# A change to a kernel

A Trainium2 kernel in raw Bass. Each change is traced through the code before it is run; then its result is given, and at the end why.

## The inputs

From the reference program:

~~~python
kernel_name = 'mk_macaron_d1_jaxref_r4_a3cb0b'
~~~

The reference program's inputs, by name, type and shape:

~~~text
L0_attn_x: float32 [2, 2048, 256]
L0_attn_Wq: float32 [256, 256]
L0_attn_bq: float32 [256]
L0_attn_Wk: float32 [256, 1024]
L0_attn_bk: float32 [1024]
L0_attn_Wv: float32 [256, 1024]
L0_attn_bv: float32 [1024]
L0_attn_Wo: float32 [1024, 256]
L0_attn_bo: float32 [256]
L0_attn_Wc: float32 [16, 64]
L0_ffn_W_r: float32 [256, 256]
L0_ffn_W_k: float32 [256, 256]
L0_ffn_W_v: float32 [256, 256]
L0_ffn_mu_r: float32 [256]
L0_ffn_mu_k: float32 [256]
~~~

## The kernel

This version passes the check below. Parts that the changes do not touch are left out, as marked.

~~~python
import concourse.bass as bass
from concourse import mybir
from contextlib import ExitStack
def macaron_block(nc, x, out, ffn_wr, ffn_wk, ffn_wv, mu_r, mu_k, wq, bq, wk_t, bk, wc_t, wv, bv, wo, bo,
                  qk_scratch, shift_scratch, den_scratch, rden_scratch):
    fp32, bf16, i32 = mybir.dt.float32, mybir.dt.bfloat16, mybir.dt.int32
    ALU, ACT, AX = mybir.AluOpType, mybir.ActivationFunctionType, mybir.AxisListType
    P = 128
    C = wq.shape[2]
    BATCH = qk_scratch.shape[0]
    T = x.shape[0] // BATCH
    KT = C // P
    CH = 512
    NCH = T // CH
    BPC = CH // P
    NBLK = T // P
    HEADS, LAT = 16, 64
    HD = C // HEADS
    PAIRS = HEADS // 2
    SLOTS = 6
    QROWS = SLOTS * HD + 1
    SCALE = LAT ** -0.5
    EPS = 1e-5
    SAFE = 35.0 / SCALE
    MARGIN = 1.01
    MASKED = -3.0e38
    UNITS = []
# ... lines 28 to 30 left out
    NU = len(UNITS)
    FIRST = [u for u in range(NU) if u == 0 or UNITS[u - 1][0] != UNITS[u][0]]
    LAST = [u for u in range(NU) if u == NU - 1 or UNITS[u + 1][0] != UNITS[u][0]]
    DIAG = [sum(UNITS[v][3] for v in range(u)) for u in range(NU)]
    NDIAG = NCH * BPC
    NP_BUF = 4
    PV_LAG = 3
    GROUPS = NCH // 2
    assert NU % NP_BUF == 0 and NU % 2 == 0
    ctx = ExitStack()
    with ctx:
        def sb(name, shape, dt=fp32):
            return ctx.enter_context(nc.sbuf_tensor(name, shape, dt))
        def sem(name):
            return ctx.enter_context(nc.semaphore(name))
# ... lines 46 to 57 left out
        tri = sb("tri", [P, P])
# ... lines 59 to 64 left out
        flag = sb("flag", [1, 1], i32)
        qs = [sb(f"qs{i}", [P, 2, T], bf16) for i in range(2)]
        ks = [sb(f"ks{i}", [P, 2, T], bf16) for i in range(2)]
        vb = [sb(f"vb{i}", [P, NBLK, P]) for i in range(2)]
        probs = [sb(f"probs{i}", [P, 2, CH]) for i in range(NP_BUF)]
# ... lines 70 to 73 left out
        def view(t, k, n, shape):
            flat = t[:].rearrange("p a b -> p (a b)")[:, 2 * k:2 * (k + n)].bitcast(fp32)
            return flat.rearrange("p (a b) -> p a b", a=shape[0])
        W = CH * KT
# ... lines 78 to 95 left out
        pa, pb, pc, pd = (ctx.enter_context(nc.psum_tensor(n, [P, 2, CH], fp32)) for n in ("pa", "pb", "pc", "pd"))
        scores = [pa, pb]
        banks = [t[:, i, :] for t in (pa, pb, pc, pd) for i in range(2)]
# ... lines 99 to 101 left out
        out_stored = [sem(f"out_stored{c}") for c in range(NCH)]
# ... lines 103 to 105 left out
        xnt_made, xnt_copied = sem("xnt_made"), sem("xnt_copied")
        mixed = sem("mixed")
        gate_made, gate_ready = sem("gate_made"), sem("gate_ready")
        k_made, k_relu, kact_ready = sem("k_made"), sem("k_relu"), sem("kact_ready")
        ffn_made, ffn_read, ffn_added = sem("ffn_made"), sem("ffn_read"), sem("ffn_added")
# ... lines 111 to 113 left out
        q_saved, k_saved = sem("q_saved"), sem("k_saved")
# ... lines 115 to 117 left out
        over_ready, over_counted, flag_ready = sem("over_ready"), sem("over_counted"), sem("flag_ready")
        pair_loaded = [sem(f"pair_loaded{i}") for i in range(2)]
# ... lines 120 to 122 left out
        den_sent, den_back, rden_made, rden_sent, rden_back = (
            sem("den_sent"), sem("den_back"), sem("rden_made"), sem("rden_sent"), sem("rden_back"))
        y_scaled, bo_added, o_made, o_added = sem("y_scaled"), sem("bo_added"), sem("o_made"), sem("o_added")
        g_loaded, g_scored, g_read, g_max, g_sent = (
            sem("g_loaded"), sem("g_scored"), sem("g_read"), sem("g_max"), sem("g_sent"))
        LN_TURNS, FFN_TURNS, VT = 3 * NCH, 2 * NCH, BPC * 2
        def ln(b, st, c):
            return b * LN_TURNS + (st * NCH + c)
        def ff(b, w, c):
            return b * FFN_TURNS + (w * NCH + c)
        def wait_alone(eng, s, count):
            eng.wait_ge(s, count)
            eng.sem_inc(waited, 1)
        block = ctx.enter_context(nc.Block())
        @block.sync
        def _(sp):
            sp.dma_start(wk_raw, wk_t).then_inc(wk_loaded, 16)
            sp.dma_start(b_k_raw[:], bk).then_inc(wk_loaded, 16)
            sp.wait_ge(wc_zeroed, 1)
            for i in range(2):
                sp.dma_start(wc_pair[i * LAT:(i + 1) * LAT, i * HD:(i + 1) * HD], wc_t).then_inc(wc_loaded, 16)
            for dst, src in ((w_r, ffn_wr), (w_k, ffn_wk), (w_v, ffn_wv), (mur, mu_r), (muk, mu_k), (w_q, wq),
                             (b_q, bq), (w_val, wv), (w_o, wo)):
                sp.dma_start(dst[:], src).then_inc(w_loaded, 16)
            sp.dma_start(b_val[:], bv.to_broadcast([P, HEADS * LAT])).then_inc(w_loaded, 16)
            sp.dma_start(b_o[:], bo.to_broadcast([P, C])).then_inc(w_loaded, 16)
            def load_pair(b, p, par):
                def head_rows_of(what, part):
                    src = qk_scratch[b, what, part, bass.ds(p * (2 * HD), 2 * HD), :]
                    return src.rearrange("(h d) t -> d h t", h=2)
                for s, (qp, kp) in enumerate(((0, 0), (0, 1), (0, 2), (1, 0), (1, 1), (2, 0))):
                    sp.dma_start(qs[par][s * HD:(s + 1) * HD, :, :], head_rows_of(0, qp)).then_inc(pair_loaded[par], 16)
                    sp.dma_start(ks[par][s * HD:(s + 1) * HD, :, :], head_rows_of(1, kp)).then_inc(pair_loaded[par], 16)
                src = shift_scratch[b, bass.ds(p * 2, 2), :].rearrange("(o h) t -> o h t", o=1)
                sp.dma_start(qs[par][QROWS - 1:QROWS, :, :], src).then_inc(pair_loaded[par], 16)
                sp.dma_start(vb[par][:].rearrange("p a b -> p (a b)"),
                             slots[:, bass.ds(p, 1), :].rearrange("p o n -> p (o n)")).then_inc(pair_loaded[par], 16)
            def reciprocals(n):
                for g in range(GROUPS):
                    sp.wait_ge(den_copied, n * GROUPS + (2 + g + 1))
                    sp.dma_start(den_scratch[g], den[0:P:32, g, :]).then_inc(den_sent, 16)
                sp.wait_ge(den_sent, n * (16 * GROUPS) + 16 * GROUPS)
                sp.dma_start(den_c[:], den_scratch.rearrange("g r (a c) -> (g r a) c", c=2 * T // P)).then_inc(den_back, 16)
                sp.wait_ge(rden_made, n + 1)
                sp.dma_start(rden_scratch.rearrange("g r (a c) -> (g r a) c", c=2 * T // P), rden_c[:]).then_inc(rden_sent, 16)
                sp.wait_ge(rden_sent, n * 16 + 16)
                sp.wait_ge(y_scaled, n)
                for h in range(2):
                    src = rden_scratch.rearrange("g (c h) n -> h (g c) n", h=2)[h:h + 1]
                    sp.dma_start(rden[h * LAT:(h + 1) * LAT, :, :],
                                 src.to_broadcast([LAT, NCH, CH])).then_inc(rden_back, 16)
            with sp.Fori(0, BATCH) as b:
                for c in range(NCH):
                    sp.wait_ge(out_stored[c], b * 16)
                    if c == 0:
                        pass
                    rows = x[bass.ds(b * T + c * CH, CH), :].rearrange("(n p) c -> p n c", p=P)
                    sp.dma_start(x_sb[:, c * BPC:(c + 1) * BPC, :], rows).then_inc(x_loaded[c], 16)
                for c in range(NCH):
                    for what, parts, split, saved in ((0, q_parts, q_split, q_saved), (1, k_parts, k_split, k_saved)):
                        sp.wait_ge(split, b * NCH + (c + 1))
                        dst = qk_scratch[b, what, :, :, c * CH:(c + 1) * CH].rearrange("s (f p) t -> p (s f) t", p=P)
                        sp.dma_start(dst, parts.rearrange("p s f t -> p (s f) t")).then_inc(saved, 16)
                sp.wait_ge(shift_ready, b + 1)
                sp.dma_start(shift_scratch[b], shift).then_inc(shift_saved, 16)
                wait_alone(sp, q_saved, b * (16 * NCH) + 16 * NCH)
                wait_alone(sp, k_saved, b * (16 * NCH) + 16 * NCH)
                wait_alone(sp, shift_saved, b * 16 + 16)
                wait_alone(sp, v_stored, b * (NCH * VT) + NCH * VT)
                wait_alone(sp, valued, b * (PAIRS * NU) + NP_BUF)
                for par in range(2):
                    load_pair(b, par, par)
                with sp.Fori(0, PAIRS // 2) as pp:
                    for par in range(2):
# ... lines 197 to 203 left out
                for c in range(NCH):
                    sp.wait_ge(ffn_added, ff(b, 1, c) + 1)
                    rows = out[bass.ds(b * T + c * CH, CH), :].rearrange("(n p) c -> p n c", p=P)
                    sp.dma_start(rows, x_sb[:, c * BPC:(c + 1) * BPC, :]).then_inc(out_stored[c], 16)
            for c in range(NCH):
                sp.wait_ge(out_stored[c], 16 * BATCH)
            sp.wait_ge(rden_back, 32 * PAIRS * BATCH)
        @block.tensor
        def _(pe):
            mm = nc.tensor.matmul
            def transposes(b, st, c):
                pe.wait_ge(xn_ready, ln(b, st, c) + 1)
                pe.wait_ge(xnt_copied, ln(b, st, c))
                if st == 2 and c == 0:
                    pe.wait_ge(o_added, b * NBLK + (NBLK - 6))
                for ft in range(KT):
                    for i in range(BPC):
                        last = nc.tensor.transpose(pa[:, ft, i * P:(i + 1) * P], xn[c % 2][:, i, ft * P:(ft + 1) * P],
                                                   ident[:])
                last.then_inc(xnt_made, 1)
            def ffn(b, w):
                st = 2 * w
                transposes(b, st, 0)
                for c in range(NCH):
                    pe.wait_ge(mixed, ff(b, w, c) + 1)
                    pe.wait_ge(gate_ready, ff(b, w, c))
                    if w == 1 and c == 0:
                        pe.wait_ge(o_added, b * NBLK + (NBLK - 2))
                    for i in range(BPC):
                        for kt in range(KT):
                            last = mm(pc[:, i // 2, (i % 2) * C:(i % 2 + 1) * C], x_r[c % 2][:, kt, i * P:(i + 1) * P],
                                      w_r[:, kt, :], start=kt == 0, stop=kt == KT - 1)
                    last.then_inc(gate_made, 1)
                    pe.wait_ge(k_relu, ff(b, w, c))
                    for mt in range(KT):
                        for kt in range(KT):
                            last = mm(pb[:, mt, :], w_k[:, kt, mt * P:(mt + 1) * P], x_k[c % 2][:, kt, :],
                                      start=kt == 0, stop=kt == KT - 1)
                    last.then_inc(k_made, 1)
                    if c + 1 < NCH:
                        transposes(b, st, c + 1)
                    pe.wait_ge(kact_ready, ff(b, w, c) + 1)
                    pe.wait_ge(ffn_read, ff(b, w, c))
                    if w == 1 and c == 0:
                        pe.wait_ge(o_added, b * NBLK + NBLK)
                    for i in range(BPC):
                        for kt in range(KT):
                            last = mm(pd[:, i // 2, (i % 2) * C:(i % 2 + 1) * C], kact[c % 2][:, kt, i * P:(i + 1) * P],
                                      w_v[:, kt, :], start=kt == 0, stop=kt == KT - 1)
                    last.then_inc(ffn_made, 1)
            def projections(b):
                transposes(b, 1, 0)
                for c in range(NCH):
                    turn = b * NCH + c
                    pe.wait_ge(xnt_copied, ln(b, 1, c) + 1)
                    if c == 0:
                        pe.wait_ge(k_relu, ff(b, 0, NCH - 1) + 1)
                        pe.wait_ge(gate_ready, ff(b, 0, NCH - 1) + 1)
                        pe.wait_ge(ffn_read, ff(b, 0, NCH - 1) + 1)
                    else:
                        pe.wait_ge(norms_read, turn)
                    xt = xnt[c % 2][:, :, 1:CH + 1]
                    for dst, wt, made in ((pb, w_q, q_made), (pc, w_kc, kp_made)):
                        if dst is pc and c > 0:
                            pe.wait_ge(kp_copied, turn)
                        for mt in range(KT):
                            for kt in range(KT):
                                last = mm(dst[:, mt, :], wt[:, kt, mt * P:(mt + 1) * P], xt[:, kt, :],
                                          start=kt == 0, stop=kt == KT - 1)
                        last.then_inc(made, 1)
                    for i in range(VT):
                        if i == VT // 2 and c + 1 < NCH:
                            transposes(b, 1, c + 1)
                        if c > 0 or i > 1:
                            pe.wait_ge(v_stored, turn * VT + (i - 1))
                        blk, half = i // 2, i % 2
                        for kt in range(KT):
                            last = mm(pd[:, i % 2, :], xt[:, kt, blk * P:(blk + 1) * P],
                                      w_val[:, kt, half * CH:(half + 1) * CH], start=kt == 0, stop=kt == KT - 1)
                        last.then_inc(v_made, 1)
                    pe.wait_ge(squares, turn * 2 + 2)
                    for what in range(2):
                        for ft in range(KT):
                            last = mm(pb[0:HEADS, what, :], head_rows[:, ft, :], sq[what][:, ft, :],
                                      start=ft == 0, stop=ft == KT - 1)
                    last.then_inc(norms_made, 1)
                pe.wait_ge(over_ready, b + 1)
                wait_alone(pe, norms_read, (b + 1) * NCH)
                mm(pb[0:1, 0, 0:1], over[:], ones[0:HEADS, 0:1], start=True, stop=True).then_inc(over_counted, 1)
            def score(n, par, u):
                c, j, off, _ = UNITS[u]
                pe.wait_ge(exped, n * NU + (u + 1))
                for h in range(2):
                    last = mm(scores[u % 2][:, h, off:], ks[par][0:QROWS, h, j * P:(j + 1) * P],
                              qs[par][0:QROWS, h, c * CH + off:(c + 1) * CH], start=True, stop=True)
                last.then_inc(scored, 1)
# ... lines 300 to 311 left out
            def denominators(n, g):
                last_unit = LAST[2 * g + 1]
                pe.wait_ge(summed, n * NU + (last_unit + NP_BUF + 1))
                pe.wait_ge(den_copied, n * GROUPS + (g + 1))
                for r in range(4):
                    last = mm(pd[32 * r:32 * (r + 1), g, :], ones[:], acc[2 * g + r // 2][:, r % 2, :],
                              start=True, stop=True)
                last.then_inc(den_made, 1)
# ... lines 320 to 337 left out
            with pe.Fori(0, BATCH) as b:
                ffn(b, 0)
                projections(b)
                wait_alone(pe, ones_rows, b * 2 + 2)
                with pe.Fori(0, PAIRS // 2) as pp:
                    n0 = b * PAIRS + pp * 2
                    for s in range(2 * NU + PV_LAG):
                        if s < 2 * NU:
                            par, u = divmod(s, NU)
                            if u == 0:
                                pe.wait_ge(pair_loaded[par], (b * (PAIRS // 2) + pp) * (16 * 14) + 16 * 14)
                            score(n0 + par, par, u)
                        v = s - PV_LAG
# ... lines 351 to 356 left out
                for half in range(2):
                    for p in range(PAIRS):
                        if half == 0:
                            pe.wait_ge(y_scaled, b * PAIRS + (p + 1))
                        for j in range(8):
                            blk = half * 8 + j
                            if p == 0 and half == 1:
                                pe.wait_ge(o_added, b * NBLK + (j + 1))
                            if p == 0 and half == 0 and j == 0:
                                pe.wait_ge(exped, (b + 1) * (PAIRS * NU) + 2)
                                pe.wait_ge(y_copied, (b + 1) * (PAIRS * NCH) + 2)
                                pe.wait_ge(den_copied, (b + 1) * (PAIRS * GROUPS) + 2)
                            last = mm(banks[j][:, 0:C], slots[:, p, blk * P:(blk + 1) * P], w_o[:, p, :],
                                      start=p == 0, stop=p == PAIRS - 1)
# ... lines 371 to 374 left out
        def _(act):
            A = nc.scalar.activation
            def copy_xnt(b, st, c):
                act.wait_ge(xnt_made, ln(b, st, c) + 1)
                if st != 1:
                    act.wait_ge(mixed, ff(b, st // 2, c))
                elif c < 2:
                    act.wait_ge(mixed, ff(b, 1, 0))
                else:
                    act.wait_ge(v_made, (b * NCH + (c - 1)) * VT)
                A(xnt[c % 2][:, :, 1:CH + 1], pa[:], ACT.Copy).then_inc(xnt_copied, 1)
            def ffn(b, w):
                copy_xnt(b, 2 * w, 0)
                for c in range(NCH):
                    act.wait_ge(gate_made, ff(b, w, c) + 1)
                    if c >= 2:
                        act.wait_ge(ffn_read, ff(b, w, c - 1))
                    A(gate[c % 2].rearrange("p (a b) c -> p a (b c)", a=2), pc[:], ACT.Sigmoid).then_inc(gate_ready, 1)
                    act.wait_ge(k_made, ff(b, w, c) + 1)
                    if c >= 2:
                        act.wait_ge(ffn_made, ff(b, w, c - 1))
                    A(kact[c % 2][:], pb[:], ACT.Relu).then_inc(k_relu, 1)
                    act.wait_ge(k_relu, ff(b, w, c) + 1)
                    A(kact[c % 2][:], kact[c % 2][:], ACT.Square).then_inc(kact_ready, 1)
                    if c + 1 < NCH:
                        copy_xnt(b, 2 * w, c + 1)
            act.sem_inc(exped, 2)
            act.sem_inc(y_copied, 2)
            act.sem_inc(den_copied, 2)
            act.wait_ge(kc_done, 1)
            A(w_kc[:], pa[:, :, 0:C], ACT.Copy).then_inc(kc_copied, 1)
            A(b_kc[:], pb[:, 0, 0:KT], ACT.Copy).then_inc(kc_copied, 1)
            act.wait_ge(w_loaded, 16 * 11)
            act.wait_ge(kc_copied, 2)
            with act.Fori(0, BATCH) as b:
                ffn(b, 0)
                copy_xnt(b, 1, 0)
                for c in range(NCH):
                    turn = b * NCH + c
                    for what, (src, dst, bias, made, copied) in enumerate(((pb, qf, b_q, q_made, q_copied),
                                                                           (pc, kf, b_kc, kp_made, kp_copied))):
                        act.wait_ge(made, turn + 1)
                        if c > 0:
                            act.wait_ge((q_split, k_split)[what], turn)
                        for mt in range(KT):
                            last = A(dst[:, mt, :], src[:, mt, :], ACT.Identity, bias=bias[:, mt:mt + 1])
                        last.then_inc(copied, 1)
                    if c > 0:
                        act.wait_ge(norms_made, turn)
                    for what, (src, copied) in enumerate(((qf, q_copied), (kf, kp_copied))):
                        act.wait_ge(copied, turn + 1)
                        A(sq[what], src, ACT.Square).then_inc(squares, 1)
                    if c + 1 < NCH:
                        copy_xnt(b, 1, c + 1)
                act.wait_ge(bound_inputs, b + 1)
                A(qnorm, qnorm, ACT.Sqrt, scale=kmax[:, 0:1]).then_inc(bound_ready, 1)
                with act.Fori(0, PAIRS // 2) as pp:
                    n0 = b * PAIRS + pp * 2
                    def y_copy(v, c):
                        n, par = n0 + v // NU, v // NU
                        act.wait_ge(valued, n * NU + (LAST[c] + NP_BUF + 1))
                        dst = slots[:, bass.ds(pp * 2 + par, 1), c * CH:(c + 1) * CH].rearrange("p o n -> p (o n)")
                        A(dst, pc[:, c % 2, :], ACT.Copy).then_inc(y_copied, 1)
                    def den_copy(v, g):
                        n = n0 + v // NU
                        act.wait_ge(den_made, n * GROUPS + (g + GROUPS + 1))
                        act.wait_ge(den_sent, n * (16 * GROUPS))
                        A(den[:, g, :], pd[:, g, :], ACT.Copy).then_inc(den_copied, 1)
                    for s in range(2 * NU + 1):
                        if s < 2 * NU:
                            par, u = divmod(s, NU)
                            n, off = n0 + par, UNITS[u][2]
                            act.wait_ge(scored, n * NU + (u + 1))
                            act.wait_ge(valued, n * NU + (u + 1))
                            act.wait_ge(summed, n * NU + (u + 1))
                            A(probs[u % NP_BUF][:, :, off:], scores[u % 2][:, :, off:], ACT.Exp,
                              scale=SCALE).then_inc(exped, 1)
# ... lines 452 to 459 left out
        def _(pool):
            g = nc.gpsimd
            g.memset(wc_pair[:], 0.0).then_inc(wc_zeroed, 1)
            g.memset(ident[:], 0.0).then_inc(pool_step, 1)
            g.memset(ones[:], 1.0).then_inc(consts_set, 1)
            g.memset(eps_half[:], -0.5).then_inc(pool_step, 1)
            g.memset(head_rows[:], 1.0).then_inc(pool_step, 1)
            g.memset(tri[:], 0.0).then_inc(pool_step, 1)
            pool.wait_ge(pool_step, 4)
            g.affine_select(out=ident[:], in_=ident[:], compare_op=ALU.not_equal, fill=1.0, base=0,
                            pattern=[[-1, P]], channel_multiplier=1).then_inc(ident_set, 1)
            g.affine_select(out=tri[:], in_=tri[:], compare_op=ALU.is_ge, fill=MASKED, base=0,
                            pattern=[[-1, P]], channel_multiplier=1).then_inc(consts_set, 1)
            hr = head_rows[:]
            g.affine_select(out=hr, in_=hr, compare_op=ALU.is_ge, fill=0.0, base=0,
                            pattern=[[P, KT], [-HD, HEADS]], channel_multiplier=1).then_inc(pool_step, 1)
            pool.wait_ge(pool_step, 5)
            g.affine_select(out=hr, in_=hr, compare_op=ALU.is_ge, fill=0.0, base=HD - 1,
                            pattern=[[-P, KT], [HD, HEADS]], channel_multiplier=-1).then_inc(consts_set, 1)
            def ln_power(b, st, c):
                turn = ln(b, st, c)
                wait_alone(pool, stats_ready, turn + 1)
                g.tensor_scalar(rstd[:, c % 2, :], mv[:, c % 2, :, 1], EPS, None, ALU.add).then_inc(pool_step, 1)
                pool.wait_ge(pool_step, turn + 6)
                g.tensor_tensor(rstd[:, c % 2, :], rstd[:, c % 2, :], eps_half[:], ALU.pow).then_inc(rstd_ready, 1)
            with pool.Fori(0, BATCH) as b:
                for st in range(2):
                    for c in range(NCH):
                        ln_power(b, st, c)
                pool.wait_ge(xn_ready, ln(b, 1, NCH - 1) + 1)
                pool.wait_ge(w_loaded, 16 * 11)
                for i in range(NBLK):
                    g.tensor_tensor(x_sb[:, i, :], x_sb[:, i, :], b_o[:], ALU.add).then_inc(bo_added, 1)
                def scale_y(n, p):
                    pool.wait_ge(rden_back, n * 32 + 32)
                    pool.wait_ge(y_copied, n * NCH + (NCH + 2))
                    y = slots[:, bass.ds(p, 1), :].rearrange("p o n -> p (o n)")
                    g.tensor_tensor(y, y, rden[:].rearrange("p a b -> p (a b)"), ALU.mult).then_inc(y_scaled, 1)
                with pool.Fori(0, PAIRS // 2) as pp:
                    n0 = b * PAIRS + pp * 2
                    for par in range(2):
                        for u, (c, j, off, diag) in enumerate(UNITS):
                            if diag:
                                wait_alone(pool, exped, (n0 + par) * NU + (u + 3))
                                tile = probs[u % NP_BUF][:, :, off:off + P]
                                g.affine_select(out=tile, in_=tile, compare_op=ALU.is_ge, fill=0.0, base=0,
                                                pattern=[[0, 2], [1, P]], channel_multiplier=-1).then_inc(masked, 1)
                            if u == LAST[2]:
                                if par == 0:
                                    with pool.If(pp > 0):
                                        before = nc.s_assert_within(
                                            pp * 2 - 1, 0, PAIRS - 1,
                                            skip_runtime_bounds_check_because="the first turn is left out")
                                        scale_y(n0 - 1, before)
                                else:
                                    scale_y(n0, pp * 2)
                scale_y(b * PAIRS + (PAIRS - 1), PAIRS - 1)
                for c in range(NCH):
                    ln_power(b, 2, c)
        @block.vector
        def _(dve):
            v = nc.vector
            count = [0]
            def link(b, ins, alone=False):
                count[0] += 1
                ins.then_inc(dve_step, 1)
                (wait_alone if alone else type(dve).wait_ge)(dve, dve_step, b * STEPS + count[0])
            def ln_stats(b, st, c):
                if st == 0:
                    dve.wait_ge(x_loaded[c], b * 16 + 16)
                elif st == 1:
                    dve.wait_ge(ffn_added, ff(b, 0, c) + 1)
                else:
                    dve.wait_ge(o_added, b * NBLK + (c + 1) * BPC)
                for i in range(BPC):
                    last = v.bn_stats(stats[:, c % 2, i, :], x_sb[:, c * BPC + i, :])
                link(b, last, alone=True)
                for i in range(BPC):
                    last = v.bn_aggr(mv[:, c % 2, i, :], stats[:, c % 2, i, :])
                last.then_inc(stats_ready, 1)
            def ln_apply(b, st, c):
                turn = ln(b, st, c)
                dve.wait_ge(rstd_ready, turn + 1)
                if c >= 2:
                    dve.wait_ge(xnt_made, turn - 1)
                elif st > 0:
                    dve.wait_ge(xnt_made, ln(b, st, 0))
                for i in range(BPC):
                    last = v.tensor_scalar(xn[c % 2][:, i, :], x_sb[:, c * BPC + i, :], mv[:, c % 2, i, 0:1],
                                           rstd[:, c % 2, i:i + 1], ALU.subtract, ALU.mult)
                last.then_inc(xn_ready, 1)
            def mix(b, w, c):
                cur, old = xnt[c % 2], xnt[(c + 1) % 2]
                dve.wait_ge(xnt_copied, ln(b, 2 * w, c) + 1)
                if c == 0:
                    link(b, v.memset(cur[:, :, 0:1], 0.0))
                else:
                    link(b, v.tensor_copy(cur[:, :, 0:1], old[:, :, CH:CH + 1]))
                if c >= 2:
                    dve.wait_ge(k_made, ff(b, w, c - 1))
                link(b, v.tensor_tensor(diff, cur[:, :, 1:CH + 1], cur[:, :, 0:CH], ALU.subtract))
                for dst, mu in ((x_r, mur), (x_k, muk)):
                    for kt in range(KT):
                        last = v.scalar_tensor_tensor(dst[c % 2][:, kt, :], diff[:, kt, :], mu[:, kt:kt + 1],
                                                      cur[:, kt, 0:CH], ALU.mult, ALU.add)
                last.then_inc(mixed, 1)
            def add_ffn(b, w, c):
                dve.wait_ge(ffn_made, ff(b, w, c) + 1)
                dve.wait_ge(gate_ready, ff(b, w, c) + 1)
                v.scalar_tensor_tensor(prod, pd[:].rearrange("p a (b c) -> p (a b) c", c=C), 0.5,
                                       gate[c % 2], ALU.mult, ALU.mult).then_inc(ffn_read, 1)
                dve.wait_ge(ffn_read, ff(b, w, c) + 1)
                xc = x_sb[:, c * BPC:(c + 1) * BPC, :]
                ins = v.tensor_tensor(xc, xc, prod, ALU.add)
                ins.then_inc(ffn_added, 1)
            def ffn(b, w):
                st = 2 * w
                ln_stats(b, st, 0)
                ln_apply(b, st, 0)
                for c in range(NCH):
                    if c + 1 < NCH:
                        ln_stats(b, st, c + 1)
                    mix(b, w, c)
                    if c + 1 < NCH:
                        ln_apply(b, st, c + 1)
                    add_ffn(b, w, c)
            dve.wait_ge(w_loaded, 16 * 11)
            dve.wait_ge(consts_set, 3)
            dve.sem_inc(summed, NP_BUF)
            with dve.Fori(0, BATCH) as b:
                ffn(b, 0)
                ln_stats(b, 1, 0)
                ln_apply(b, 1, 0)
                for c in range(NCH):
# ... lines 594 to 597 left out
                    def store_v(i):
                        blk, half = c * BPC + i // 2, i % 2
                        dve.wait_ge(v_made, turn * VT + (i + 1))
                        per = PAIRS // 2
                        dst = slots[:, half * per:(half + 1) * per, blk * P:(blk + 1) * P]
                        v.tensor_tensor(dst, pd[:, i % 2, :].rearrange("p (a b) -> p a b", a=per),
                                        b_val[:, half * CH:(half + 1) * CH].rearrange("p (a b) -> p a b", a=per),
                                        ALU.add).then_inc(v_stored, 1)
                    for what, (src, parts, copied, saved, split) in enumerate((
                            (qf, q_parts, q_copied, q_saved, q_split), (kf, k_parts, kp_copied, k_saved, k_split))):
                        store_v(4 * what)
                        dve.wait_ge(copied, turn + 1)
                        dve.wait_ge(saved, turn * 16)
                        link(b, v.tensor_copy(parts[:, 0], src))
                        store_v(4 * what + 1)
                        link(b, v.tensor_tensor(rest[what][:], src, parts[:, 0], ALU.subtract))
                        store_v(4 * what + 2)
                        link(b, v.tensor_copy(parts[:, 1], rest[what][:]))
                        store_v(4 * what + 3)
                        v.tensor_tensor(parts[:, 2], rest[what][:], parts[:, 1], ALU.subtract).then_inc(split, 1)
                    dve.wait_ge(norms_made, turn + 1)
                    v.tensor_copy(qnorm[:, c * CH:(c + 1) * CH], pb[0:HEADS, 0, :])
                    v.tensor_reduce(kmax4[:, c:c + 1], pb[0:HEADS, 1, :], AX.X, ALU.max).then_inc(norms_read, 1)
                dve.wait_ge(norms_read, (b + 1) * NCH)
                v.tensor_reduce(kmax[:], kmax4[:], AX.X, ALU.max).then_inc(bound_inputs, 1)
                dve.wait_ge(bound_ready, b + 1)
                v.tensor_scalar(shift, qnorm, -MARGIN, None, ALU.mult).then_inc(shift_ready, 1)
                link(b, v.tensor_reduce(kmax4[:, 0:1], qnorm, AX.X, ALU.max))
                v.tensor_scalar(over[:], kmax4[:, 0:1], SAFE, None, ALU.is_gt).then_inc(over_ready, 1)
                dve.wait_ge(over_counted, b + 1)
                v.tensor_copy(flag[:], pb[0:1, 0, 0:1]).then_inc(flag_ready, 1)
                dve.wait_ge(k_saved, b * (16 * NCH) + 16 * NCH)
                dve.wait_ge(q_saved, b * (16 * NCH) + 16 * NCH)
                for i in range(2):
                    v.memset(ks[i][QROWS - 1:QROWS, :, :], 1.0).then_inc(ones_rows, 1)
                def invert(n):
                    dve.wait_ge(den_back, n * 16 + 16)
                    v.reciprocal(rden_c[:], den_c[:]).then_inc(rden_made, 1)
                with dve.Fori(0, PAIRS // 2) as pp:
                    n0 = b * PAIRS + pp * 2
                    for par in range(2):
                        n = n0 + par
                        for u, (c, j, off, diag) in enumerate(UNITS):
# ... lines 641 to 644 left out
                            if u in FIRST:
                                dve.wait_ge(den_made, n * GROUPS + (c // 2 + 1))
                                v.tensor_copy(acc[c][:], probs[u % NP_BUF][:]).then_inc(summed, 1)
                            else:
                                dve.wait_ge(summed, n * NU + (u + NP_BUF))
                                a = acc[c][:, :, off:]
                                v.tensor_tensor(a, a, probs[u % NP_BUF][:, :, off:], ALU.add).then_inc(summed, 1)
                            if u == 16:
                                if par == 0:
# ... lines 654 to 665 left out
STEPS = 53
_IN = ["x", "ffn_wr", "ffn_wk", "ffn_wv", "mu_r", "mu_k", "wq", "bq", "wk_t", "bk", "wc_t", "wv", "bv", "wo", "bo"]
# ... lines 668 to 670 left out
    def rows(w, n=128):
        return np.ascontiguousarray(w.reshape(-1, n, w.shape[-1]).transpose(1, 0, 2))
    def cols(v, n=128):
        return np.ascontiguousarray(v.reshape(-1, n).T)
# ... lines 675 to 683 left out
def kernel(**inputs):
# ... lines 685 to 691 left out
    ins = [nc.dram_tensor(f"in_{k}", arrays[f"in_{k}"].shape, mybir.dt.from_np(arrays[f"in_{k}"].dtype),
                          kind="ExternalInput").ap() for k in _IN]
    out = nc.dram_tensor("out", (batch * t, c), mybir.dt.float32, kind="ExternalOutput").ap()
    qk = nc.dram_tensor("qk_scratch", (batch, 2, 3, c, t), mybir.dt.bfloat16, kind="Internal").ap()
    shift = nc.dram_tensor("shift_scratch", (batch, heads, t), mybir.dt.bfloat16, kind="Internal").ap()
    den = nc.dram_tensor("den_scratch", (2, 4, 512), mybir.dt.float32, kind="Internal").ap()
    rden = nc.dram_tensor("rden_scratch", (2, 4, 512), mybir.dt.float32, kind="Internal").ap()
# ... lines 699 to 702 left out
~~~

## The check

Each version is built for the chip and then run in the instruction-level simulator with its race detector on. The run must end, and the outputs must be finite and agree with the reference within bounds. A version can fail by a data race, a semaphore race, a deadlock, NaN or inf, wrong values, a read of memory that it has not written, or a refusal by the build. The simulator fills memory that was never written with NaN and refuses most reads of bytes that still belong to an earlier tile.

## Change 1, to the kernel above

~~~diff
--- before.py
+++ after.py
@@ -17,8 +17,8 @@
     HEADS, LAT = 16, 64
     HD = C // HEADS
     PAIRS = HEADS // 2
-    SLOTS = 6
-    QROWS = SLOTS * HD + 1
+    PRODUCTS = ((0, 0), (0, 1), (0, 2), (1, 0), (1, 1), (2, 0))
+    QROWS = len(PRODUCTS) * HD + 1
     SCALE = LAT ** -0.5
     EPS = 1e-5
     SAFE = 35.0 / SCALE
@@ -123,8 +123,8 @@
         den_sent, den_back, rden_made, rden_sent, rden_back = (
             sem("den_sent"), sem("den_back"), sem("rden_made"), sem("rden_sent"), sem("rden_back"))
         y_scaled, bo_added, o_made, o_added = sem("y_scaled"), sem("bo_added"), sem("o_made"), sem("o_added")
-        g_loaded, g_scored, g_read, g_max, g_sent = (
-            sem("g_loaded"), sem("g_scored"), sem("g_read"), sem("g_max"), sem("g_sent"))
+        g_loaded, g_scored, g_read, g_max, g_sent, g_step = (
+            sem("g_loaded"), sem("g_scored"), sem("g_read"), sem("g_max"), sem("g_sent"), sem("g_step"))
         LN_TURNS, FFN_TURNS, VT = 3 * NCH, 2 * NCH, BPC * 2
         def ln(b, st, c):
             return b * LN_TURNS + (st * NCH + c)
@@ -133,9 +133,18 @@
         def wait_alone(eng, s, count):
             eng.wait_ge(s, count)
             eng.sem_inc(waited, 1)
+        G_TURNS, G_STEPS = 2 * NBLK, 4
+        g_part = sb("g_part", [P, NCH + 1])
+        g_diag = probs[0][:, 0, 0:P]
+        g_top = sb("g_top", [P, 1])
+        g_shift = sb("g_shift", [P, 2, NBLK], bf16)
+        def g_turn(b, p, i):
+            return (b * PAIRS + p) * G_TURNS + i
         block = ctx.enter_context(nc.Block())
         @block.sync
         def _(sp):
+            for s in (q_saved, k_saved, den_sent, g_sent, *out_stored):
+                sp.sem_inc(s, 16)
             sp.dma_start(wk_raw, wk_t).then_inc(wk_loaded, 16)
             sp.dma_start(b_k_raw[:], bk).then_inc(wk_loaded, 16)
             sp.wait_ge(wc_zeroed, 1)
@@ -146,13 +155,14 @@
                 sp.dma_start(dst[:], src).then_inc(w_loaded, 16)
             sp.dma_start(b_val[:], bv.to_broadcast([P, HEADS * LAT])).then_inc(w_loaded, 16)
             sp.dma_start(b_o[:], bo.to_broadcast([P, C])).then_inc(w_loaded, 16)
+            def part_rows(b, p, what, part):
+                src = qk_scratch[b, what, part, bass.ds(p * (2 * HD), 2 * HD), :]
+                return src.rearrange("(h d) t -> d h t", h=2)
             def load_pair(b, p, par):
-                def head_rows_of(what, part):
-                    src = qk_scratch[b, what, part, bass.ds(p * (2 * HD), 2 * HD), :]
-                    return src.rearrange("(h d) t -> d h t", h=2)
-                for s, (qp, kp) in enumerate(((0, 0), (0, 1), (0, 2), (1, 0), (1, 1), (2, 0))):
-                    sp.dma_start(qs[par][s * HD:(s + 1) * HD, :, :], head_rows_of(0, qp)).then_inc(pair_loaded[par], 16)
-                    sp.dma_start(ks[par][s * HD:(s + 1) * HD, :, :], head_rows_of(1, kp)).then_inc(pair_loaded[par], 16)
+                for s, (qp, kp) in enumerate(PRODUCTS):
+                    rows = slice(s * HD, (s + 1) * HD)
+                    sp.dma_start(qs[par][rows, :, :], part_rows(b, p, 0, qp)).then_inc(pair_loaded[par], 16)
+                    sp.dma_start(ks[par][rows, :, :], part_rows(b, p, 1, kp)).then_inc(pair_loaded[par], 16)
                 src = shift_scratch[b, bass.ds(p * 2, 2), :].rearrange("(o h) t -> o h t", o=1)
                 sp.dma_start(qs[par][QROWS - 1:QROWS, :, :], src).then_inc(pair_loaded[par], 16)
                 sp.dma_start(vb[par][:].rearrange("p a b -> p (a b)"),
@@ -161,19 +171,19 @@
                 for g in range(GROUPS):
                     sp.wait_ge(den_copied, n * GROUPS + (2 + g + 1))
                     sp.dma_start(den_scratch[g], den[0:P:32, g, :]).then_inc(den_sent, 16)
-                sp.wait_ge(den_sent, n * (16 * GROUPS) + 16 * GROUPS)
+                sp.wait_ge(den_sent, n * (16 * GROUPS) + 16 * GROUPS + 16)
                 sp.dma_start(den_c[:], den_scratch.rearrange("g r (a c) -> (g r a) c", c=2 * T // P)).then_inc(den_back, 16)
                 sp.wait_ge(rden_made, n + 1)
                 sp.dma_start(rden_scratch.rearrange("g r (a c) -> (g r a) c", c=2 * T // P), rden_c[:]).then_inc(rden_sent, 16)
                 sp.wait_ge(rden_sent, n * 16 + 16)
-                sp.wait_ge(y_scaled, n)
+                sp.wait_ge(y_scaled, n + 1)
                 for h in range(2):
                     src = rden_scratch.rearrange("g (c h) n -> h (g c) n", h=2)[h:h + 1]
                     sp.dma_start(rden[h * LAT:(h + 1) * LAT, :, :],
                                  src.to_broadcast([LAT, NCH, CH])).then_inc(rden_back, 16)
             with sp.Fori(0, BATCH) as b:
                 for c in range(NCH):
-                    sp.wait_ge(out_stored[c], b * 16)
+                    sp.wait_ge(out_stored[c], b * 16 + 16)
                     if c == 0:
                         pass
                     rows = x[bass.ds(b * T + c * CH, CH), :].rearrange("(n p) c -> p n c", p=P)
@@ -185,11 +195,27 @@
                         sp.dma_start(dst, parts.rearrange("p s f t -> p (s f) t")).then_inc(saved, 16)
                 sp.wait_ge(shift_ready, b + 1)
                 sp.dma_start(shift_scratch[b], shift).then_inc(shift_saved, 16)
-                wait_alone(sp, q_saved, b * (16 * NCH) + 16 * NCH)
-                wait_alone(sp, k_saved, b * (16 * NCH) + 16 * NCH)
+                wait_alone(sp, q_saved, b * (16 * NCH) + 16 * NCH + 16)
+                wait_alone(sp, k_saved, b * (16 * NCH) + 16 * NCH + 16)
                 wait_alone(sp, shift_saved, b * 16 + 16)
                 wait_alone(sp, v_stored, b * (NCH * VT) + NCH * VT)
                 wait_alone(sp, valued, b * (PAIRS * NU) + NP_BUF)
+                wait_alone(sp, flag_ready, b + 1)
+                general = sp.value_load(flag[0:1, 0:1], min_val=0, max_val=HEADS)
+                with sp.If(general > 0):
+                    with sp.Fori(0, PAIRS) as p:
+                        for s, (qp, kp) in enumerate(PRODUCTS):
+                            rows = slice(s * HD, (s + 1) * HD)
+                            sp.dma_start(qs[0][rows, :, :], part_rows(b, p, 0, qp)).then_inc(g_loaded, 16)
+                            sp.dma_start(ks[0][rows, :, :], part_rows(b, p, 1, kp)).then_inc(g_loaded, 16)
+                        sp.wait_ge(g_max, b * PAIRS + p + 1)
+                        dst = shift_scratch[b, bass.ds(p * 2, 2), :].rearrange("h (n p) -> p h n", p=P)
+                        with nc.allow_non_contiguous_dma(reason="a column of maxima becomes a row"):
+                            sp.dma_start(dst, g_shift[:]).then_inc(g_sent, 16)
+                        wait_alone(sp, g_sent, (b * PAIRS + p) * 16 + 32)
+                with sp.Else():
+                    sp.sem_inc(g_loaded, PAIRS * len(PRODUCTS) * 32)
+                    sp.sem_inc(g_sent, PAIRS * 16)
                 for par in range(2):
                     load_pair(b, par, par)
                 with sp.Fori(0, PAIRS // 2) as pp:
@@ -206,14 +232,14 @@
                     rows = out[bass.ds(b * T + c * CH, CH), :].rearrange("(n p) c -> p n c", p=P)
                     sp.dma_start(rows, x_sb[:, c * BPC:(c + 1) * BPC, :]).then_inc(out_stored[c], 16)
             for c in range(NCH):
-                sp.wait_ge(out_stored[c], 16 * BATCH)
+                sp.wait_ge(out_stored[c], 16 * BATCH + 16)
             sp.wait_ge(rden_back, 32 * PAIRS * BATCH)
         @block.tensor
         def _(pe):
             mm = nc.tensor.matmul
             def transposes(b, st, c):
                 pe.wait_ge(xn_ready, ln(b, st, c) + 1)
-                pe.wait_ge(xnt_copied, ln(b, st, c))
+                pe.wait_ge(xnt_copied, ln(b, st, c) + 1)
                 if st == 2 and c == 0:
                     pe.wait_ge(o_added, b * NBLK + (NBLK - 6))
                 for ft in range(KT):
@@ -225,8 +251,8 @@
                 st = 2 * w
                 transposes(b, st, 0)
                 for c in range(NCH):
-                    pe.wait_ge(mixed, ff(b, w, c) + 1)
-                    pe.wait_ge(gate_ready, ff(b, w, c))
+                    pe.wait_ge(mixed, ff(b, w, c) + 1 + 1)
+                    pe.wait_ge(gate_ready, ff(b, w, c) + 1)
                     if w == 1 and c == 0:
                         pe.wait_ge(o_added, b * NBLK + (NBLK - 2))
                     for i in range(BPC):
@@ -234,7 +260,7 @@
                             last = mm(pc[:, i // 2, (i % 2) * C:(i % 2 + 1) * C], x_r[c % 2][:, kt, i * P:(i + 1) * P],
                                       w_r[:, kt, :], start=kt == 0, stop=kt == KT - 1)
                     last.then_inc(gate_made, 1)
-                    pe.wait_ge(k_relu, ff(b, w, c))
+                    pe.wait_ge(k_relu, ff(b, w, c) + 1)
                     for mt in range(KT):
                         for kt in range(KT):
                             last = mm(pb[:, mt, :], w_k[:, kt, mt * P:(mt + 1) * P], x_k[c % 2][:, kt, :],
@@ -243,7 +269,7 @@
                     if c + 1 < NCH:
                         transposes(b, st, c + 1)
                     pe.wait_ge(kact_ready, ff(b, w, c) + 1)
-                    pe.wait_ge(ffn_read, ff(b, w, c))
+                    pe.wait_ge(ffn_read, ff(b, w, c) + 1)
                     if w == 1 and c == 0:
                         pe.wait_ge(o_added, b * NBLK + NBLK)
                     for i in range(BPC):
@@ -255,11 +281,11 @@
                 transposes(b, 1, 0)
                 for c in range(NCH):
                     turn = b * NCH + c
-                    pe.wait_ge(xnt_copied, ln(b, 1, c) + 1)
+                    pe.wait_ge(xnt_copied, ln(b, 1, c) + 1 + 1)
                     if c == 0:
-                        pe.wait_ge(k_relu, ff(b, 0, NCH - 1) + 1)
-                        pe.wait_ge(gate_ready, ff(b, 0, NCH - 1) + 1)
-                        pe.wait_ge(ffn_read, ff(b, 0, NCH - 1) + 1)
+                        pe.wait_ge(k_relu, ff(b, 0, NCH - 1) + 1 + 1)
+                        pe.wait_ge(gate_ready, ff(b, 0, NCH - 1) + 1 + 1)
+                        pe.wait_ge(ffn_read, ff(b, 0, NCH - 1) + 1 + 1)
                     else:
                         pe.wait_ge(norms_read, turn)
                     xt = xnt[c % 2][:, :, 1:CH + 1]
@@ -338,6 +364,23 @@
             with pe.Fori(0, BATCH) as b:
                 ffn(b, 0)
                 projections(b)
+                wait_alone(pe, flag_ready, b + 1)
+                general = pe.value_load(flag[0:1, 0:1], min_val=0, max_val=HEADS)
+                with pe.If(general > 0):
+                    with pe.Fori(0, PAIRS) as p:
+                        loads = len(PRODUCTS) * 32
+                        wait_alone(pe, g_loaded, (b * PAIRS + p) * loads + loads)
+                        for i in range(G_TURNS):
+                            h, blk = divmod(i, NBLK)
+                            pe.wait_ge(g_read, g_turn(b, p, i) + 1)
+                            for k in range(blk // BPC + 1):
+                                width = min(CH, (blk + 1) * P - k * CH)
+                                last = mm(banks[k][:, 0:width], qs[0][0:QROWS - 1, h, blk * P:(blk + 1) * P],
+                                          ks[0][0:QROWS - 1, h, k * CH:k * CH + width], start=True, stop=True)
+                            last.then_inc(g_scored, 1)
+                        wait_alone(pe, g_read, g_turn(b, p, G_TURNS) + 1)
+                with pe.Else():
+                    pe.sem_inc(g_scored, PAIRS * G_TURNS)
                 wait_alone(pe, ones_rows, b * 2 + 2)
                 with pe.Fori(0, PAIRS // 2) as pp:
                     n0 = b * PAIRS + pp * 2
@@ -357,7 +400,7 @@
                 for half in range(2):
                     for p in range(PAIRS):
                         if half == 0:
-                            pe.wait_ge(y_scaled, b * PAIRS + (p + 1))
+                            pe.wait_ge(y_scaled, b * PAIRS + (p + 1) + 1)
                         for j in range(8):
                             blk = half * 8 + j
                             if p == 0 and half == 1:
@@ -377,9 +420,9 @@
             def copy_xnt(b, st, c):
                 act.wait_ge(xnt_made, ln(b, st, c) + 1)
                 if st != 1:
-                    act.wait_ge(mixed, ff(b, st // 2, c))
+                    act.wait_ge(mixed, ff(b, st // 2, c) + 1)
                 elif c < 2:
-                    act.wait_ge(mixed, ff(b, 1, 0))
+                    act.wait_ge(mixed, ff(b, 1, 0) + 1)
                 else:
                     act.wait_ge(v_made, (b * NCH + (c - 1)) * VT)
                 A(xnt[c % 2][:, :, 1:CH + 1], pa[:], ACT.Copy).then_inc(xnt_copied, 1)
@@ -388,16 +431,18 @@
                 for c in range(NCH):
                     act.wait_ge(gate_made, ff(b, w, c) + 1)
                     if c >= 2:
-                        act.wait_ge(ffn_read, ff(b, w, c - 1))
+                        act.wait_ge(ffn_read, ff(b, w, c - 1) + 1)
                     A(gate[c % 2].rearrange("p (a b) c -> p a (b c)", a=2), pc[:], ACT.Sigmoid).then_inc(gate_ready, 1)
                     act.wait_ge(k_made, ff(b, w, c) + 1)
                     if c >= 2:
                         act.wait_ge(ffn_made, ff(b, w, c - 1))
                     A(kact[c % 2][:], pb[:], ACT.Relu).then_inc(k_relu, 1)
-                    act.wait_ge(k_relu, ff(b, w, c) + 1)
+                    act.wait_ge(k_relu, ff(b, w, c) + 1 + 1)
                     A(kact[c % 2][:], kact[c % 2][:], ACT.Square).then_inc(kact_ready, 1)
                     if c + 1 < NCH:
                         copy_xnt(b, 2 * w, c + 1)
+            for s in (xnt_copied, gate_ready, k_relu):
+                act.sem_inc(s, 1)
             act.sem_inc(exped, 2)
             act.sem_inc(y_copied, 2)
             act.sem_inc(den_copied, 2)
@@ -438,7 +483,7 @@
                     def den_copy(v, g):
                         n = n0 + v // NU
                         act.wait_ge(den_made, n * GROUPS + (g + GROUPS + 1))
-                        act.wait_ge(den_sent, n * (16 * GROUPS))
+                        act.wait_ge(den_sent, n * (16 * GROUPS) + 16)
                         A(den[:, g, :], pd[:, g, :], ACT.Copy).then_inc(den_copied, 1)
                     for s in range(2 * NU + 1):
                         if s < 2 * NU:
@@ -460,6 +505,7 @@
         def _(pool):
             g = nc.gpsimd
             g.memset(wc_pair[:], 0.0).then_inc(wc_zeroed, 1)
+            pool.sem_inc(y_scaled, 1)
             g.memset(ident[:], 0.0).then_inc(pool_step, 1)
             g.memset(ones[:], 1.0).then_inc(consts_set, 1)
             g.memset(eps_half[:], -0.5).then_inc(pool_step, 1)
@@ -550,7 +596,7 @@
                 last.then_inc(xn_ready, 1)
             def mix(b, w, c):
                 cur, old = xnt[c % 2], xnt[(c + 1) % 2]
-                dve.wait_ge(xnt_copied, ln(b, 2 * w, c) + 1)
+                dve.wait_ge(xnt_copied, ln(b, 2 * w, c) + 1 + 1)
                 if c == 0:
                     link(b, v.memset(cur[:, :, 0:1], 0.0))
                 else:
@@ -565,10 +611,10 @@
                 last.then_inc(mixed, 1)
             def add_ffn(b, w, c):
                 dve.wait_ge(ffn_made, ff(b, w, c) + 1)
-                dve.wait_ge(gate_ready, ff(b, w, c) + 1)
+                dve.wait_ge(gate_ready, ff(b, w, c) + 1 + 1)
                 v.scalar_tensor_tensor(prod, pd[:].rearrange("p a (b c) -> p (a b) c", c=C), 0.5,
                                        gate[c % 2], ALU.mult, ALU.mult).then_inc(ffn_read, 1)
-                dve.wait_ge(ffn_read, ff(b, w, c) + 1)
+                dve.wait_ge(ffn_read, ff(b, w, c) + 1 + 1)
                 xc = x_sb[:, c * BPC:(c + 1) * BPC, :]
                 ins = v.tensor_tensor(xc, xc, prod, ALU.add)
                 ins.then_inc(ffn_added, 1)
@@ -586,6 +632,8 @@
             dve.wait_ge(w_loaded, 16 * 11)
             dve.wait_ge(consts_set, 3)
             dve.sem_inc(summed, NP_BUF)
+            for s in (ffn_read, mixed, g_read):
+                dve.sem_inc(s, 1)
             with dve.Fori(0, BATCH) as b:
                 ffn(b, 0)
                 ln_stats(b, 1, 0)
@@ -607,7 +655,7 @@
                             (qf, q_parts, q_copied, q_saved, q_split), (kf, k_parts, kp_copied, k_saved, k_split))):
                         store_v(4 * what)
                         dve.wait_ge(copied, turn + 1)
-                        dve.wait_ge(saved, turn * 16)
+                        dve.wait_ge(saved, turn * 16 + 16)
                         link(b, v.tensor_copy(parts[:, 0], src))
                         store_v(4 * what + 1)
                         link(b, v.tensor_tensor(rest[what][:], src, parts[:, 0], ALU.subtract))
@@ -626,10 +674,38 @@
                 v.tensor_scalar(over[:], kmax4[:, 0:1], SAFE, None, ALU.is_gt).then_inc(over_ready, 1)
                 dve.wait_ge(over_counted, b + 1)
                 v.tensor_copy(flag[:], pb[0:1, 0, 0:1]).then_inc(flag_ready, 1)
-                dve.wait_ge(k_saved, b * (16 * NCH) + 16 * NCH)
-                dve.wait_ge(q_saved, b * (16 * NCH) + 16 * NCH)
+                dve.wait_ge(k_saved, b * (16 * NCH) + 16 * NCH + 16)
+                dve.wait_ge(q_saved, b * (16 * NCH) + 16 * NCH + 16)
                 for i in range(2):
                     v.memset(ks[i][QROWS - 1:QROWS, :, :], 1.0).then_inc(ones_rows, 1)
+                general = dve.value_load(flag[0:1, 0:1], min_val=0, max_val=HEADS)
+                with dve.If(general > 0):
+                    with dve.Fori(0, PAIRS) as p:
+                        wait_alone(dve, g_sent, (b * PAIRS + p) * 16 + 16)
+                        for i in range(G_TURNS):
+                            h, blk = divmod(i, NBLK)
+                            k, low = blk // BPC, blk % BPC * P
+                            turn = g_turn(b, p, i)
+                            def g_link(ins, step):
+                                ins.then_inc(g_step, 1)
+                                dve.wait_ge(g_step, turn * G_STEPS + step)
+                            g_link(v.memset(g_part[:], MASKED), 1)
+                            dve.wait_ge(g_scored, turn + 1)
+                            for full in range(k):
+                                v.tensor_reduce(g_part[:, full:full + 1], banks[full][:], AX.X, ALU.max)
+                            if low:
+                                v.tensor_reduce(g_part[:, k:k + 1], banks[k][:, 0:low], AX.X, ALU.max)
+                            g_link(v.tensor_tensor(g_diag, banks[k][:, low:low + P], tri[:], ALU.add), 2)
+                            g_link(v.tensor_reduce(g_part[:, NCH:NCH + 1], g_diag, AX.X, ALU.max), 3)
+                            g_link(v.tensor_reduce(g_top[:], g_part[:], AX.X, ALU.max), 4)
+                            last = v.tensor_scalar(g_shift[:, h, blk:blk + 1], g_top[:], -1.0, None, ALU.mult)
+                            last.then_inc(g_read, 1)
+                        dve.wait_ge(g_read, g_turn(b, p, G_TURNS) + 1)
+                        dve.sem_inc(g_max, 1)
+                with dve.Else():
+                    dve.sem_inc(g_step, PAIRS * G_TURNS * G_STEPS)
+                    dve.sem_inc(g_read, PAIRS * G_TURNS)
+                    dve.sem_inc(g_max, PAIRS)
                 def invert(n):
                     dve.wait_ge(den_back, n * 16 + 16)
                     v.reciprocal(rden_c[:], den_c[:]).then_inc(rden_made, 1)
~~~

### Trace

1. The hunks in order.
- `SLOTS` becomes `PRODUCTS`, six tuples. `QROWS` is `len(PRODUCTS) * HD + 1`.
- `g_step` is added.
- New items are `g_part`, `g_diag` (inside `probs[0]`), `g_top`, `g_shift`, `g_turn`, `G_TURNS` and `G_STEPS`.
- SP adds 16 to `q_saved`, `k_saved`, `den_sent`, `g_sent` and each `out_stored`. Its printed waits on them rise by 16.
- `load_pair` is refactored through `part_rows`.
- SP gains a flag load, an If that loads `qs[0]`/`ks[0]` and stores `g_shift`, and an Else.
- PE waits on `xnt_copied`, `mixed`, `gate_ready`, `k_relu`, `ffn_read` and `y_scaled` rise by 1. PE gains an If that scores into `banks[0..3]`.
- ACT and Pool add the initial ones. ACT waits rise.
- DVE adds one to `ffn_read`, `mixed` and `g_read`. It gains a flag load and an If with maxima.

2. Do the shifted counts still name the same events? `xnt_copied` starts at 1. `transposes` at turn 0 waits for 1, `mix` waits for 2 and projections wait for `ln(b, 1, c) + 1 + 1`. With NCH = 4 the last projection turn of b=0 is ln=7, so the wait is 9, which is one initial plus eight copies. `gate_ready` in `add_ffn` waits for `ff + 2`, the initial one plus this turn's. `k_relu` before `Square` waits for 2 at turn 0. `mixed` for PE is 2 at turn 0, and for the ACT copy it is 1. `ffn_read` before the add is 2. All agree.

3. The SP-side offsets. `q_saved` at b=0 ends at 16+64, and `wait_alone(sp, q_saved, ... + 16 * NCH + 16)` asks for 80. DVE asks for `turn * 16 + 16`, so turn 3 asks for 64, the initial 16 plus three stores. `den_sent` after n=0 holds 16+32, matching `n * 32 + 32 + 16`. `out_stored[c]` at b=1 is asked for 32. `y_scaled` for p=7, b=0 is asked for 9, which is one plus eight scalings. The Trainium skill's DMA page says a DMA semaphore must be 0 at first DMA use. Here `sp.sem_inc(s, 16)` precedes the DMAs. All later targets include those 16, and they stay multiples of 16. The counts stay sound, though a builder rule about this cannot be settled from the printed lines.

4. The new SP branch. Each p issues twelve loads, hence 192 on `g_loaded`. PE waits for `(b*8+p)*192+192`: 192 at p=0, 960 at p=4, 1536 at p=7. The Else adds `8*6*32` = 1536. No later load is in flight before `g_max` and `g_sent` have been waited on, so 192 cannot be filled by a later pair. `g_sent` starts at 16. The wait after the first store is for 32, and after p=7 it is 144. The Else adds 128, giving 144 too.

5. Can the loads overwrite aliased q or k parts, or can `load_pair` overwrite live rows? The `q_saved`, `k_saved`, `shift_saved`, `v_stored` and `valued` waits stand in front. The DVE ones row is 96, while the loads cover 0..95 (C=256 from the 16-row heads and a 97-row operand). The final `g_sent` follows `g_max`, which follows all reads of the scores. That closes reuse of `qs[0]`. It also closes rewriting `shift_scratch` before `load_pair` reads it.

6. PE scoring. NBLK = 16, so G_TURNS = 32. For blk=0, k=0 has width 128. For blk=6, k=0 has 512 and k=1 has 384. For blk=15, four banks have 512 each. One matmul stays in one bank. The `g_read` wait at i=0 is 1 (initial), at i=16 it is 17, and after the loop it is 33. The DVE waits for `g_scored` at `turn + 1`. Can an engine still be reading `pa` or `pb`? `pa` is closed by the last `xnt_copied` wait, `pb` norms by `norms_read`, and `pb[0:1,0,0:1]` by `flag_ready`. No bank conflict appears.

7. DVE turn 0. The memset of `g_part` is linked to step 1. The partial reductions are followed by the `g_diag` op linked to step 2, which completes behind them. `g_top` is linked to step 4 before `g_shift` reads it. At turn 31 the step target is 31*4+4 = 128. All of `g_part` is written by the memset. For blk=6 the full bank goes to column 0, the 256 columns before the diagonal go to column 1, and the diagonal goes to column 4. `tri` has p-f >= 0 kept as zero, which is causal for query partitions. The next overwrite of `g_top` follows `g_scored`, whose matmul follows `g_read`. `g_shift` reuse for the next p follows `wait_alone(dve, g_sent, ...)`.

8. `g_diag` borrows `probs[0]`. ACT first writes it after `scored`, and PE reaches `score` only after `wait_alone(pe, g_read, g_turn(b, p, G_TURNS) + 1)`. The attention's reads of `probs[0]` in the previous batch end before `o_added`, which `ln_stats` at st 2 awaits. If an omitted view put `shift` there, the first `g_scored` would still follow SP's `shift_saved` wait.

9. The Else arms. DVE adds 1024 to `g_step`, 256 to `g_read` and 8 to `g_max`. PE adds 256 to `g_scored`. These equal the general path's totals, so a batch of either kind leaves the same counts and no wait starves.

10. Who orders each read of `flag`? The writer is `v.tensor_copy(flag[:], pb[0:1, 0, 0:1]).then_inc(flag_ready, 1)` on DVE. SP has `wait_alone(sp, flag_ready, b + 1)` before `sp.value_load`. PE has `wait_alone(pe, flag_ready, b + 1)` before its own. On DVE the lines between the write and `general = dve.value_load(flag[0:1, 0:1], ...)` are waits on `k_saved` and `q_saved`, then two memsets carrying `ones_rows`. `flag_ready` is not waited on.

11. Do those waits imply it? `q_saved` and `k_saved` come from stores issued after the splits, and SP issues them before it even awaits `shift_ready`. They can complete before the flag copy. `ones_rows` is not awaited by DVE, so the memsets order nothing for the sequencer. `over_counted` precedes the copy, so it cannot signal its end.

12. Does issue order on DVE close it? `value_load` fills a register used for the branch, so the sequencer needs the value. The Trainium skill's PSUM page says the sequencer waits only for prior instructions to be dispatched, not completed. Its Vector page adds that pipeline drain does not make a same-engine read after write safe. The kernel itself awaits a semaphore at same-engine dependences through `link` and `g_link`. Nothing printed orders the copy's write with this load. It happens in every batch, also when the flag is zero. A stale value could also send DVE down a different arm from SP and PE.

13. Remaining places. PE's next batch write behind `over_counted` cannot touch `flag`. SP's and PE's reads of `flag` precede work that DVE awaits before the next copy. The new SBUF tensors add about a hundred bytes per partition.

14. Forecast: counts, banks and the borrowed buffer hold. The one unclosed access is the DVE register load of `flag` against DVE's own copy, on the common path of the first batch. A race report there is expected. The remaining doubt is whether the detector treats a register load as ordered behind its engine's earlier writes.

Verdict before the run: it fails with a data race (chance of passing: 35 in 100).

### Result

The version failed with a data race.

~~~text
RaceCondition: Single-core race (core 0)
READ(flag) without proper synchronization with prior op WRITE(flag) which is DVE instruction #205, but this READ is only synchronized with DVE instructions through #204.
Prior Instruction I-4240 : DVE TensorCopy wait:S[over_counted]>=R[DVE_tmp_4226] out=[dt.int32@flag_set:[[1, 1], [1, 1]]] in=[dt.float32@pb_set:[[1024, 1], [1, 1]]]  update:S[flag_ready]++1
Current Instruction I-4250 : DVE TensorLoad out=[R[DVE_tmp_load_flag_4249]] in=[dt.int32@flag_set:[[1, 1], [1, 1]]] 
~~~

## Trying a fix

Step 10 found this fault. DVE instruction #205 is the `v.tensor_copy` that writes `flag` and adds to `flag_ready`; the TensorLoad is DVE's `value_load`, synchronized only through #204. A repair can make DVE await `flag_ready` at `b + 1` before that load, as SP and PE do.

~~~diff
--- before.py
+++ after.py
@@ -679,4 +679,5 @@
                 for i in range(2):
                     v.memset(ks[i][QROWS - 1:QROWS, :, :], 1.0).then_inc(ones_rows, 1)
+                wait_alone(dve, flag_ready, b + 1)
                 general = dve.value_load(flag[0:1, 0:1], min_val=0, max_val=HEADS)
                 with dve.If(general > 0):
~~~

The copy adds to `flag_ready` on completion, so a wait for `b + 1` on DVE orders the write before the load in every batch. `flag_ready` has no initial offset and one increment per batch, so the count is reached. `wait_alone` also raises `waited`, which no printed line awaits. The remaining risk is a second fault that the first report hid, in the new arms or in left-out lines whose counts were shifted. Chance of passing: 77 in 100.

The patched version passed the check.

The run confirms the cause and shows that no further fault stops this check; the patched version was not run on a chip. The patch cures the fault: the load now follows the copy's completion. It keeps the whole change. SP and PE already wait on `flag_ready` before their own loads, so the printed code shows no other place to mend.

## Why change 1 failed

The Trainium skill gives the deciding rule: its PSUM page says the sequencer waits only for dispatch of earlier engine instructions, and its Vector page says the drain does not make a same-engine read after write safe. Before the change no printed line read `flag`. A chip could load a stale flag, and DVE could take another arm than SP and PE, for example letting SP store a `g_shift` that DVE had not computed.

The trace in hindsight. The forecast was right. Steps 10 to 12 decided it, and they hold. Step 14's doubt whether the detector orders a register load behind its engine's writes is settled: it does not. The passing run of the patched version also settles step 3's doubt about the builder accepting the initial 16. Recounted: 192, 1536, 144, 33, 128 and 1024 hold. Step 5's C=256 and step 6's NBLK = 16 were inferred, though `blk = half * 8 + j` over two halves and the two `C`-wide halves of a 512-column bank support them.

To carry over. When a change adds a register load of an SBUF value, check that on each loading engine, the one that wrote the value included, a wait or an explicit drain orders the load after the write's completion. A wait may be on the writer's own semaphore or on one whose count implies that the write has completed.
